# A change to a kernel

A Trainium2 kernel in raw Bass. Each change is traced through the code before it is run; then its result is given, and at the end why.

## The inputs

From the reference program:

~~~python
kernel_name = 'mk_macaron_d1_jaxref_r4_82ab8d'
~~~

The reference program's inputs, by name, type and shape:

~~~text
L0_attn_x: float32 [8, 1024, 256]
L0_attn_w_qkv: float32 [768, 256]
L0_attn_w_gated: float32 [256, 256]
L0_attn_w_proj: float32 [256, 256]
L0_attn_gn_weight: float32 [256]
L0_attn_gn_bias: float32 [256]
L0_ffn_router_w: float32 [256, 8]
L0_ffn_w1: float32 [8, 256, 1024]
L0_ffn_w2: float32 [8, 1024, 256]
L0_ffn_bias: float32 [1, 1, 256]
~~~

## The kernel

This version passes the check below. Parts that the changes do not touch are left out, as marked.

~~~python
import numpy as np
import concourse.bass as bass
from concourse import mybir
from contextlib import ExitStack
DT = mybir.dt
ALU = mybir.AluOpType
ACT = mybir.ActivationFunctionType
AX = mybir.AxisListType
P = 128
B, T, C = 8, 1024, 256
N = B * T
NT = T // P
KC = C // P
H, D = 16, 16
HH = H // KC
E, TOPK, FF = 8, 2, 1024
# ... lines 17 to 20 left out
GE = 2 * CAP // G
# ... lines 22 to 24 left out
ROWS = N + G
# ... lines 26 to 32 stand in the diff
    for name, n in CONST_COLS.items():
# ... lines 34 to 38 left out
class Count:
    def __init__(self):
        self.n, self.shift = 0, 0
    def up(self, k=1):
        self.n += k
        return self.n + self.shift
    def enter(self, i, per):
        self.per, self.start, self.shift = per, self.n, i * per
# ... lines 47 to 49 left out
def macaron_kernel(nc, x_in, w_qkv, w_gated, w_proj, gn_w, gn_b, router_w, w1, w2, f_bias,
# ... lines 51 to 53 left out
    with ctx:
        def sb(name, shape, dt=fp32, mem=ctx):
            return mem.enter_context(nc.sbuf_tensor(name, shape, dt))
# ... lines 57 to 63 left out
        K_ = {n: cst[:, a:b] for n, (a, b) in at.items()}
        ident, before, causal, headmean = (K_[n] for n in ("ident", "before", "causal", "headmean"))
        ones = sb("ones", [P, P])
        hbias = sb("hbias", [P, C])
        gnw, gnb = sb("gnw", [P, KC]), sb("gnb", [P, KC])
        rw = sb("rw", [P, KC, E])
        wTh, wTl = sb("wTh", [P, KC, 5 * C], f32r), sb("wTl", [P, KC, 5 * C], f32r)
        W_QK, W_V, W_G, W_P = 0, 2 * C, 3 * C, 4 * C
        wraw = sb("wraw", [P, 10, C])
        zrow = sb("zrow", [P, GT, C])
# ... lines 74 to 80 stand in the diff
                                   rs=sb(n + "_rs", [P, NT]), nm=sb(n + "_nm", [P, NT]))
        lnf, lnr = stats("lnf"), stats("lnr")
        gst, gmv = sb("gst", [P, KC, NT, 6]), sb("gmv", [P, KC, 2])
        gsm, gdv = sb("gsm", [P, 8, KC]), sb("gdv", [P, KC, 2 * NT])
        dl, ex, d2 = (sb(n, [P, NT, E]) for n in ("dl", "ex", "d2"))
        key = sb("key", [P, TOPK, NT, E])
        oh = sb("oh", [P, TOPK, NT, E])
# ... lines 88 to 90 left out
        red = sb("red", [P, 4, NT])
# ... lines 92 to 109 left out
            xn_odd = yb_both[:, 0:NT, :]
# ... lines 111 to 121 stand in the diff
        ygh, ygl = sb("ygh", [P, KC, T], f32r), sb("ygl", [P, KC, T], f32r)
        bank = [ctx.enter_context(nc.psum_tensor(f"bank{i}", [P, 512], fp32)) for i in range(8)]
        S0 = sems("setup", "const vec rw zero acc_z out_z xn_z slot0 slot1 rope wraw wT wTh wTl bias memset base passed")
        RN = "x x_odd lnst lnmv lnrv lnrs lnnm xn xnst trp trp_r xT xT_r sm sm_r exp link pay scat scat1 sent stored half o"
        R = [sems(f"route{r}", RN) for r in range(2)]
        F = [sems(f"ffn{r}", "w1raw w2raw w1h w1l w2h w2l tab0 tab1 tab2 tab3 xe0 xe1 xT xh xl up gelu hh hl down y add")
             for r in range(2)]
        A = sems("attn", "x lnst lnmv lnrv lnrs lnnm xn qk qk_r v v_r t t_r roped vz qkT qm "
# ... lines 130 to 138 left out
        def _(sp):
# ... lines 140 to 161 left out
            for k in range(KC):
                half = lambda v: v[k * P:(k + 1) * P].rearrange("(p a) -> p a", a=1)
# ... lines 164 to 212 left out
            def front(b):
# ... lines 214 to 235 left out
        def _(pool):
# ... lines 237 to 264 left out
            def ffn(r):
# ... lines 266 to 278 left out
                def add(p, j, end):
                    if not end:
                        held(pool, f.y, p * GE * GT + (j + 1) * GT)
                    if not (isinstance(p, int) and p == 0 and j == 0):
                        held(pool, f.add, p * (GE * GT * 16) + j * GT * 16)
                    for t in range(GT):
                        if end:
                            held(pool, f.y, p * GE * GT + j * GT + t + 1)
                        pool.indirect_dma_start(
                            out=dst, out_offset=bass.IndirectOffsetOnAxis(ap=tabu[:, j, t, 0:1], axis=0),
                            in_=yb[j % 2][:, t, :], in_offset=None, compute_op=ALU.add,
                            bounds_check=ROWS - 1, oob_is_err=True).then_inc(f.add, 16)
# ... lines 291 to 293 left out
                gather(1, [(f.tab1, 16)])
# ... lines 295 to 304 stand in the diff
                    pair(0, False, (0, 1, 2, 3))
# ... lines 306 to 313 left out
            def gn_power(b):
                held(pool, A.grv, b + 1)
                pool.tensor_tensor(gsm[:, 3, :], gsm[:, 2, :], K_["mhalf"][:, 0:KC], ALU.pow).then_inc(A.grs, 1)
            def residual_power(b):
                power(R[1], lnr, b)
            def half_bias(b, t):
                held(pool, R[1].xn, b * NT + t + 1)
                pool.tensor_tensor(xr[:, t, :], xr[:, t, :], hbias[:], ALU.add).then_inc(R[1].half, 1)
            def rotated(b, i):
                held(pool, A.qk_r, b * NT + i + 2)
                pool.tensor_tensor(qk[:, i % 2, :], rt1[:, i % 2, :], rt2[:, i % 2, :], ALU.add).then_inc(A.roped, 1)
            def first_output(b, tail):
                held(pool, A.y_r, b * NT + 2)
                if tail is not None:
                    held(pool, A.yg, tail * KC + KC)
# ... lines 329 to 336 stand in the diff
                        if i == 0:
                            gn_power(tail)
                        if sent is not None:
# ... lines 340 to 344 left out
                        if OUT_AT[i][-1:] == (NT - 1,):
                            residual_power(tail)
                    if front is not None and STATS_AT[i][-1:] == (NT - 1,):
# ... lines 348 to 353 stand in the diff
                sequence(b + 1, b, b + 2, b - 1)
# ... lines 355 to 364 left out
        def _(pe):
            pe.wait_ge(S0.const, 16)
            def route_tile(r, b, t, xn, tr_free, tr_full):
                S = R[r]
                pe.wait_ge(S.xn, b * NT + t + 1)
                tr_free(t)
                for k in range(KC):
                    last = pe.transpose(bank[1 + t % 2][:, k * P:(k + 1) * P], xn[:, t, k * P:(k + 1) * P], ident)
                last.then_inc(tr_full(t), 1)
                if t >= 2:
                    logits(S, b, t - 2)
            def counts(r, b):
                S = R[r]
                pe.wait_ge(S.link, b * LINKS + OH_LINK)
                pe.wait_ge(S.sm_r, b * 2 + 2)
                pe.matmul(bank[7][:, 0:RT * E], before, oh[:].rearrange("p k t e -> p (k t e)"), start=True, stop=True)
                pe.matmul(bank[7][:, RT * E:2 * RT * E], ones[:], oh[:].rearrange("p k t e -> p (k t e)"), start=True, stop=True)\
                    .then_inc(S.sm, 1)
            def logits(S, b, t):
                pe.wait_ge(S.xT, b * NT + t + 1)
                if t == 0:
                    pe.wait_ge(S.sm_r, b * 2 + 1)
                for k in range(KC):
                    last = pe.matmul(bank[7][:, t * E:(t + 1) * E], xrT[:, t % 4, k, :], rw[:, k, :],
                                     start=(k == 0), stop=(k == KC - 1))
                last.then_inc(S.xT_r if t < NT - 1 else S.sm, 1)
# ... lines 391 to 400 left out
            def ffn(r):
# ... lines 402 to 411 left out
                def up(j, fj, up_free):
                    if up_free is not None:
                        pe.wait_ge(f.gelu, up_free)
                    n = 0
                    for k in range(KC):
                        w = slice(fj * P, (fj + 1) * P)
                        for a, c in ((w1h, xh), (w1h, xl), (w1l, xh)):
                            last = pe.matmul(bank[fj % 2][:], a[:, k, w], c[j % 2][:, k, :], start=(n == 0), stop=(n == 5))
                            n += 1
                    last.then_inc(f.up, 1)
# ... lines 422 to 473 left out
            c1, c2 = Count(), Count()
            shared, fulls, frees = (c1, c2), (A.v, A.t), (A.v_r, A.t_r)
            def front_tile(b, t):
                pe.wait_ge(A.xn, b * NT + t + 2)
                pe.wait_ge(frees[t % 2], shared[t % 2].up())
                for k in range(KC):
                    last = pe.transpose(bank[1 + t % 2][:, k * P:(k + 1) * P], xn_f[:, t % 4, k * P:(k + 1) * P], ident)
                last.then_inc(fulls[t % 2], 1)
            def split_product(out, x_h, x_l, w_h, w_l, weights_left=False):
                n = 0
                for k in range(KC):
                    for x, w in ((x_h, w_h), (x_h, w_l), (x_l, w_h)):
                        a, c = (w, x) if weights_left else (x, w)
                        last = pe.matmul(out, a(k), c(k), start=(n == 0), stop=(n == 3 * KC - 1))
                        n += 1
# ... lines 489 to 532 stand in the diff
                    pe.wait_ge(A.ygl, b * KC + KC)
                if nth >= 2:
# ... lines 535 to 605 stand in the diff
            sequence(B - 1, B - 2, None)
            head_means(B - 1)
            head_variances(B - 1)
            for t in range(NT):
# ... lines 610 to 619 stand in the diff
            act.sem_inc(R[0].trp_r, 2)
            def normalise(S, ln, dst, src, t):
                act.activation(dst, src[:, t, :], ACT.Identity, bias=ln.nm[:, t:t + 1], scale=ln.rs[:, t:t + 1]).then_inc(S.xn, 1)
            def evac(S, b, t, tr_full, tr_read):
                tr_full(t)
                if t >= 4:
                    act.wait_ge(S.xT_r, b * (NT - 1) + t - 3)
                act.activation(xrT[:, t % 4, :, :], bank[1 + t % 2][:, 0:KC * P].rearrange("p (k x) -> p k x", k=KC), ACT.Copy)\
                    .then_inc(S.xT, 1)
                tr_read(t)
            def exponents(S, b):
                act.wait_ge(S.link, b * LINKS + EXP_LINK)
                act.activation(ex[:], dl[:], ACT.Exp).then_inc(S.exp, 1)
# ... lines 633 to 705 left out
            c1, c2 = Count(), Count()
            shared, fulls, frees = (c1, c2), (A.v, A.t), (A.v_r, A.t_r)
# ... lines 708 to 720 left out
            def values(b, i):
                act.wait_ge(A.v, c1.up())
                dst = vz[:, i % 2, :].rearrange("p (m a y) -> p m a y", a=4, y=D)[:, :, 0:4:3, :]
                act.activation(dst, bank[1][:, 0:C].rearrange("p (m a y) -> p m a y", a=2, y=D), ACT.Copy).then_inc(A.vz, 1)
                act.wait_ge(A.vz, b * NT + i + 1)
                act.sem_inc(A.v_r, 1)
            def gate(b, half, tail):
                if half == 0 and tail is not None:
                    act.wait_ge(A.gated, tail * KC + KC)
                for n, m in enumerate((1, 0)):
                    act.wait_ge(fulls[m], shared[m].up())
                    act.activation(gT[:, m, half * 512:(half + 1) * 512], bank[1 + m][:], ACT.Silu).then_inc(A.g, 1)
                    act.wait_ge(A.g, b * 4 + half * KC + n + 1)
                    act.sem_inc(frees[m], 1)
            def head_norm(b):
                act.wait_ge(A.gaff, b + 1)
                act.wait_ge(A.moved, b + 1)
# ... lines 738 to 747 stand in the diff
                    act.wait_ge(A.moved, tail + 1)
                dst = yT[:, :, i * P:(i + 1) * P] if i else y0[:]
                act.activation(dst, bank[5][:, 0:C].rearrange("p (k x) -> p k x", k=KC), ACT.Copy)\
                    .then_inc(A.y_r, 1)
            def gated_high(b):
                for k in range(KC):
                    act.wait_ge(A.gated, b * KC + k + 1)
                    act.activation(ygh[:, k, :], yg[:, k, :], ACT.Copy).then_inc(A.ygh, 1)
            def residual_norm(b, t):
                if t == 0:
# ... lines 758 to 779 stand in the diff
                        gate(b, GATE_AT.index(i), tail)
                    if tail is not None:
# ... lines 782 to 785 left out
                        if i == CHOICE_STEP:
                            exponents(R[1], tail)
# ... lines 788 to 815 stand in the diff
                if t < NT:
# ... lines 817 to 822 left out
        def _(dve):
            def tile_stats(S, ln, x, t):
                dve.bn_stats(ln.st[:, t, :], x[:, t, :]).then_inc(S.lnst, 1)
            def norm_stats(S, ln, b):
# ... lines 827 to 837 left out
            def norm_shift(S, ln, b):
                dve.wait_ge(S.lnrs, b + 1)
                dve.scalar_tensor_tensor(ln.nm[:], ln.mv[:, 0], -0.5, ln.rs[:], ALU.mult, ALU.mult).then_inc(S.lnnm, 1)
            te = [P, NT, E]
            over_t = lambda a: a.unsqueeze(1).to_broadcast(te)
            over_e = lambda a: a.unsqueeze(2).to_broadcast(te)
            def steps(S, b, before):
                n = [before]
                def did(ins):
                    ins.then_inc(S.link, 1)
                    n[0] += 1
                def after(step):
                    assert step <= n[0]
# ... lines 851 to 864 stand in the diff
                did(dve.scalar_tensor_tensor(key[:, 0], dl[:], 0.0, over_t(K_["revexp"]), ALU.is_ge, ALU.mult))
                after(3)
                did(dve.tensor_reduce(sel[:, 0, 0:NT], key[:, 0], AX.X, ALU.max))
# ... lines 868 to 877 left out
                after(9)
                did(dve.tensor_reduce(sel[:, 0, NT:RT], key[:, 1], AX.X, ALU.max))
# ... lines 880 to 885 stand in the diff
                dve.wait_ge(S.exp, b + 1)
                did(dve.tensor_reduce(red[:, 2, :], ex[:], AX.X, ALU.add))
# ... lines 888 to 895 stand in the diff
                after(OH_LINK + 1)
                did(dve.reciprocal(red[:, 3, :], red[:, 2, :]))
# ... lines 898 to 901 left out
                dve.tensor_tensor(pos[:], ahead, by_t(cnt[:]), ALU.subtract).then_inc(S.sm_r, 1)
                kt = lambda a: a.rearrange("p (k t) -> p k t", k=TOPK)
# ... lines 904 to 909 stand in the diff
                after(OH_LINK + 9)
                did(dve.tensor_tensor(base[:], base[:], scn[:, :, :, NT - 1], ALU.add))
# ... lines 912 to 915 left out
            def entries(r, b, q):
                S = R[r]
                did, after, n = steps(S, b, PLACE_LINK)
# ... lines 919 to 980 left out
            def ffn(r):
# ... lines 982 to 1024 left out
                with dve.Fori(1, NP - 1) as p:
                    pair(p, False)
# ... lines 1027 to 1033 stand in the diff
                    if t == 0:
                        dve.wait_ge(A.x, b * 16 + 16)
# ... lines 1036 to 1038 left out
            def front_low(b, t):
                dve.wait_ge(A.f, b * NT + t + 1)
                s = slice(t * P, (t + 1) * P)
                dve.tensor_tensor(xnl[:, :, s], bank[1 + t % 2][:, 0:C].rearrange("p (k x) -> p k x", k=KC), xnh[:, :, s].bitcast(fp32),
                                  ALU.subtract).then_inc(A.fl, 1)
                dve.wait_ge(A.fl, b * NT + t + 1)
                dve.sem_inc((A.v_r, A.t_r)[t % 2], 1)
            def rotate(b, i):
                dve.wait_ge(A.qk, b * NT + i + 1)
                two = lambda a: a.rearrange("p (c w) -> p c w", w=2)
                dve.tensor_tensor(rt1[:, i % 2, :], bank[0][:], rope[:, i % NT, 0, :], ALU.mult)
# ... lines 1050 to 1059 stand in the diff
                    dve.bn_stats(gst[:, k, i, :], yT[:, k, i * P:(i + 1) * P] if i else y0[:, k, :]).then_inc(A.gst, 1)
            def norm_steps(b, before):
                n = [before]
                def link(ins):
                    ins.then_inc(A.glink, 1)
                    n[0] += 1
                    dve.wait_ge(A.glink, b * GLINKS + n[0])
                return link
            def channels(b):
                link = norm_steps(b, 0)
# ... lines 1070 to 1072 left out
                dve.tensor_scalar(gmv[:, :, 0], gsm[:, 7, :], 1.0 / (2 * NT), None, ALU.mult).then_inc(A.gmv, 1)
                dve.wait_ge(A.gmv, b + 1)
                link(dve.tensor_tensor(gdv[:], part[:, :, :, 1], gmv[:, :, 0:1].to_broadcast([P, KC, 2 * NT]), ALU.subtract))
                link(dve.tensor_tensor(gdv[:], gdv[:], gdv[:], ALU.mult))
                link(dve.scalar_tensor_tensor(gdv[:], gdv[:], P / 2.0, part[:, :, :, 2], ALU.mult, ALU.add))
                dve.tensor_reduce(gmv[:, :, 1], gdv[:], AX.X, ALU.add).then_inc(A.gst2, 1)
# ... lines 1079 to 1092 stand in the diff
                link(dve.tensor_tensor(gsm[:, 4, :], gsm[:, 3, :], gnw[:], ALU.mult))
                link(dve.tensor_tensor(gsm[:, 5, :], gsm[:, 0, :], gsm[:, 4, :], ALU.mult))
                dve.tensor_tensor(gsm[:, 6, :], gnb[:], gsm[:, 5, :], ALU.subtract).then_inc(A.gaff, 1)
            def gating(b):
                for k in range(KC):
                    dve.wait_ge(A.yg, b * KC + k + 1)
                    if k == 0:
                        dve.wait_ge(A.g, b * 4 + 4)
                    dve.tensor_tensor(yg[:, k, :], yg[:, k, :], gT[:, k, :], ALU.mult).then_inc(A.gated, 1)
            def gated_low(b):
                for k in range(KC):
                    dve.wait_ge(A.ygh, b * KC + k + 1)
                    dve.tensor_tensor(ygl[:, k, :], yg[:, k, :], ygh[:, k, :].bitcast(fp32), ALU.subtract).then_inc(A.ygl, 1)
            def residual(b, t, nth):
# ... lines 1107 to 1109 left out
                dve.tensor_tensor(xr[:, t, :], xr[:, t, :], bank[3 + nth % 2][:, 0:C], ALU.add).then_inc(R[1].o, 1)
            def residual_stats(b, t):
                dve.wait_ge(R[1].o, b * NT + t + 1)
                tile_stats(R[1], lnr, xr, t)
            def residual_entries(b):
# ... lines 1115 to 1129 stand in the diff
                        norm_shift(A, lnf, front)
# ... lines 1131 to 1173 stand in the diff
                        if i == GATING_STEP:
# ... lines 1175 to 1188 left out
            for t in range(NT):
# ... lines 1190 to 1195 stand in the diff
            sequence(B - 1, B - 2, None)
# ... lines 1197 to 1207 left out
            norm_shift(R[1], lnr, B - 1)
            choices(1, B - 1)
# ... lines 1210 to 1216 stand in the diff
ROUTE_AT = ((), (), (), (), (0, 1, 2, 3), (4, 5, 6, 7), (), ())
# ... lines 1218 to 1228 stand in the diff
def shape_constants():
    p = np.arange(P)
# ... lines 1231 to 1234 left out
    def put(name, a):
        c[:, at[name][0]:at[name][1]] = a
    head = p // D
    put("ident", np.eye(P))
    put("before", p[:, None] < p[None, :])
    put("causal", p[:, None] <= p[None, :])
    same = head[:, None] == head[None, :]
# ... lines 1242 to 1248 stand in the diff
    put("slotbase", (E * CAP + np.arange(RT) // NT * (E * CAP))[None, :])
    put("mhalf", -0.5)
    put("ids", np.arange(NT)[None, :] * P + p[:, None])
    half = np.arange(0, D, 2, dtype=np.float32)
# ... lines 1253 to 1256 left out
    scale = vec[None, :] ** ((t.astype(np.float64) - T // 2) / 512.0)[:, None]
# ... lines 1258 to 1282 left out
~~~

## The check

Each version is built for the chip and then run in the instruction-level simulator with its race detector on. The run must end, and the outputs must be finite and agree with the reference within bounds. A version can fail by a data race, a semaphore race, a deadlock, NaN or inf, wrong values, a read of memory that it has not written, or a refusal by the build. The simulator fills memory that was never written with NaN and refuses most reads of bytes that still belong to an earlier tile.

## Change 1, to the kernel above

~~~diff
--- before.py
+++ after.py
@@ -26,7 +26,7 @@
 EPS = 1e-5
 BIG = 1.0e6
 RT = TOPK * NT
-CONST_COLS = dict(ident=P, before=P, causal=P, headmean=P, stateblk=C, headsel=HH, decay=KC,
+CONST_COLS = dict(ident=P, before=P, causal=P, headmean=P, stateblk=C, pairsel=2, decay=KC,
                   revexp=E, restart=RT * E, slotbase=RT, mhalf=RT, ids=NT)
 def const_at():
     at, out = 0, {}
@@ -74,7 +74,7 @@
         xb = sb("xb", [P, NT, C])
         xr = sb("xr", [P, NT, C])
         xn_r = sb("xn_r", [P, NT, C])
-        xrT = sb("xrT", [P, 4, KC, P])
+        xrT = sb("xrT", [P, NT, KC, P])
         vz = sb("vz", [P, 2, H * 2 * D])
         def stats(n):
             return Names(st=sb(n + "_st", [P, NT, 6]), mv=sb(n + "_mv", [P, 5, NT]), rv=sb(n + "_rv", [P, NT]),
@@ -111,11 +111,11 @@
         rope = sb("rope", [P, NT, 2, 2 * C])
         xnh, xnl = sb("xnh", [P, KC, T], f32r), sb("xnl", [P, KC, T], f32r)
         qk = sb("qk", [P, 2, 2 * C])
-        qkT = sb("qkT", [P, 2 * KC, P])
-        qm = sb("qm", [P, KC, HH, P])
-        aw = sb("aw", [P, 4, 4, P])
+        qkT = sb("qkT", [P, 2, 2 * KC, P])
+        qm = sb("qm", [P, 2, KC, 2, P])
+        aw = sb("aw", [P, 4, KC, 2, P])
         rt1, rt2 = sb("rt1", [P, 2, 2 * C]), sb("rt2", [P, 2, 2 * C])
-        state, stmp = sb("state", [P, KC, P]), sb("stmp", [P, KC, P])
+        state, stmp = sb("state", [P, 2, KC, P]), sb("stmp", [P, KC, P])
         xn_f = sb("xn_f", [P, 4, C])
         gT, yT, yg = sb("gT", [P, KC, T]), sb("yT", [P, KC, T]), sb("yg", [P, KC, T])
         y0 = sb("y0", [P, KC, P])
@@ -295,10 +295,10 @@
                 gather(2, [(f.tab2, 16), (f.xT, 1)])
                 def pair(p, last, late):
                     for j in range(GE):
+                        add(p, j, last and j == GE - 1)
                         g3 = j + 3
                         if not (last and g3 >= GE):
                             gather(g3 % GE, [(tabs[g3 % GE], p * 16 + 16 * (g3 // GE) + 16), (f.xT, p * GE + j + 2)])
-                        add(p, j, last and j == GE - 1)
                         if late and late[j] is not None:
                             scatter(r, late[j], late[j] if r == 0 else 0, SECOND)
                 if r == 0:
@@ -329,8 +329,8 @@
                 pool.tensor_copy(yT[:, :, 0:P], y0[:]).then_inc(A.moved, 1)
             def sequence(b, tail, front, sent):
                 for i in range(NT):
-                    if i + 1 < NT or front is not None:
-                        rotated(b, i + 1)
+                    if i + 2 < NT or front is not None:
+                        rotated(b, i + 2)
                     if i == 1:
                         first_output(b, tail)
                     if tail is not None:
@@ -348,6 +348,7 @@
                         power(A, lnf, front)
             power(A, lnf, 0)
             rotated(0, 0)
+            rotated(0, 1)
             sequence(0, None, 1, None)
             sequence(1, 0, 2, None)
             with pool.Fori(1, B - 2) as b:
@@ -489,44 +490,64 @@
                 return last
             def w_parts(first, n):
                 return (lambda k: wTh[:, k, first:first + n]), (lambda k: wTl[:, k, first:first + n])
+            def tile_parts(i):
+                s = slice(i % NT * P, (i % NT + 1) * P)
+                return (lambda k: xnh[:, k, s]), (lambda k: xnl[:, k, s])
             def project(b, i):
-                s = slice(i % NT * P, (i % NT + 1) * P)
-                x_parts = (lambda k: xnh[:, k, s]), (lambda k: xnl[:, k, s])
                 pe.wait_ge(A.fl, b * NT + i + 1)
                 pe.wait_ge(A.qk_r, b * NT + i + 1)
-                split_product(bank[0][:], *x_parts, *w_parts(W_QK, 2 * C)).then_inc(A.qk, 1)
+                split_product(bank[0][:], *tile_parts(i), *w_parts(W_QK, 2 * C)).then_inc(A.qk, 1)
+            def project_values(b, i):
+                pe.wait_ge(A.fl, b * NT + i + 1)
                 pe.wait_ge(A.v_r, c1.up())
-                split_product(bank[1][:, 0:C], *x_parts, *w_parts(W_V, C)).then_inc(A.v, 1)
+                split_product(bank[1][:, 0:C], *tile_parts(i), *w_parts(W_V, C)).then_inc(A.v, 1)
             def gate(half):
                 s = slice(half * 512, (half + 1) * 512)
                 x_parts = (lambda k: xnh[:, k, s]), (lambda k: xnl[:, k, s])
                 for m in (1, 0):
                     pe.wait_ge(frees[m], shared[m].up())
                     split_product(bank[1 + m][:], *x_parts, *w_parts(W_G + m * P, P), True).then_inc(fulls[m], 1)
-            def scores(b, i, q):
-                half, four = q % 2, q // 2
-                if half == 0:
-                    pe.wait_ge(A.qm, (b * NT + i) * 2 + four + 1)
-                pe.wait_ge(A.aw, (b * NT + i) * 4 + q + 1)
-                pe.matmul(bank[3 + half][:], qkT[:, KC + half, :], qm[:, half, four * 4:four * 4 + 4, :].rearrange("p m x -> p (m x)"),
-                          start=True, stop=True).then_inc(A.sc, 1)
-            def attend(b, i, q):
-                half, four = q % 2, q // 2
-                pe.wait_ge(A.aw, (b * NT + i) * 4 + q + 3)
-                for m in (0, 2, 1, 3):
-                    h = half * HH + four * 4 + m
-                    r = 32 * ((four * 4 + m) // 2)
-                    last = pe.matmul(bank[5][r:r + 32, half * P:(half + 1) * P], vz[:, i % 2, h * 32:(h + 1) * 32],
-                                     aw[:, q, m, :], start=False, stop=(m % 2 == 1), skip_group_check=True)
-                if q == 3:
-                    last.then_inc(A.y, 1)
+            def scores(b, i):
+                pe.wait_ge(A.qm, b * NT + i + 1)
+                for half in range(KC):
+                    for r in range(4):
+                        rows = slice(r * 32, (r + 1) * 32)
+                        last = pe.matmul(bank[SCORE_BANKS[r]][:, half * 2 * P:(half + 1) * 2 * P], qkT[rows, i % 2, KC + half, :],
+                                         qm[rows, i % 2, half, :, :].rearrange("p m x -> p (m x)"), start=True, stop=True)
+                        if half == KC - 1:
+                            last.then_inc(A.sc, 1)
+            def memory(b, i):
+                pe.wait_ge(A.stt, b * NT + i + 1)
+                pe.wait_ge(A.st_r, b * NT + i + 2)
+                for k in range(KC):
+                    pe.matmul(bank[5][:, k * P:(k + 1) * P], state[:, i % 2, k, :], qkT[:, i % 2, k, :],
+                              start=(k == 0), stop=False, skip_group_check=True)
+            def attend(b, i):
+                pe.wait_ge(A.aw, (b * NT + i) * 4 + 4)
+                for half in range(KC):
+                    for par in range(2):
+                        for r in range(4):
+                            h = half * HH + r * 2 + par
+                            last = pe.matmul(bank[5][r * 32:(r + 1) * 32, half * P:(half + 1) * P], vz[:, i % 2, h * 32:(h + 1) * 32],
+                                             aw[:, r, half, par, :], start=False, stop=(par == 1), skip_group_check=True)
+                last.then_inc(A.y, 1)
+            def new_state(b, i):
+                pe.wait_ge(A.vz, b * NT + i + 1)
+                pe.wait_ge(A.st_r, b * NT + i + 1)
+                pe.wait_ge(A.y_r, b * NT + i + 1)
+                for k in range(KC):
+                    v = vz[:, i % 2, k * HH * 32:(k + 1) * HH * 32].rearrange("p (m x) -> p m x", x=64)
+                    v = v.rearrange("p m (a y) -> p m a y", y=16)[:, :, 0:4:3, :]
+                    last = pe.matmul(bank[5][:, (2 + k) * P:(3 + k) * P], qk[:, i % 2, C + k * P:C + (k + 1) * P], v, start=True, stop=True)
+                last.then_inc(A.st, 1)
             def head_means(b):
                 pe.wait_ge(A.gmv, b + 1)
-                pe.wait_ge(R[1].sm_r, b * 2 + 1)
-                pe.matmul(bank[7][:, 0:KC], headmean, gmv[:, :, 0], start=True, stop=True).then_inc(A.gs, 1)
+                pe.wait_ge(A.v_r, c1.up())
+                pe.matmul(bank[1][:, 0:KC], headmean, gmv[:, :, 0], start=True, stop=True).then_inc(A.gs, 1)
             def head_variances(b):
                 pe.wait_ge(A.gs_r, b + 1)
-                pe.matmul(bank[7][:, 0:KC], headmean, gsm[:, 1, :], start=True, stop=True).then_inc(A.gs, 1)
+                pe.wait_ge(A.v_r, c1.up())
+                pe.matmul(bank[1][:, 0:KC], headmean, gsm[:, 1, :], start=True, stop=True).then_inc(A.gs, 1)
             def out_tile(b, t, nth):
                 s = slice(t * P, (t + 1) * P)
                 if t == 0:
@@ -535,71 +556,77 @@
                     pe.wait_ge(R[1].o, b * NT + t - 1)
                 split_product(bank[3 + nth % 2][:, 0:C], lambda k: ygh[:, k, s], lambda k: ygl[:, k, s], *w_parts(W_P, C)).then_inc(A.out, 1)
             def residual_route(b, t):
-                if t == 0:
-                    pe.wait_ge(A.grv, b + 1)
-                route_tile(1, b, t, xn_r, lambda t: pe.wait_ge(frees[t % 2], shared[t % 2].up()), lambda t: fulls[t % 2])
+                pe.wait_ge(R[1].xn, b * NT + t + 1)
+                pe.wait_ge(frees[t % 2], shared[t % 2].up())
+                for k in range(KC):
+                    last = pe.transpose(bank[1 + t % 2][:, k * P:(k + 1) * P], xn_r[:, t, k * P:(k + 1) * P], ident)
+                last.then_inc(fulls[t % 2], 1)
+            def residual_logits(b):
+                pe.wait_ge(R[1].xT, b * NT + NT)
+                pe.wait_ge(A.v_r, c1.up())
+                for t in range(NT):
+                    for k in range(KC):
+                        last = pe.matmul(bank[1][:, t * E:(t + 1) * E], xrT[:, t, k, :], rw[:, k, :], start=(k == 0), stop=(k == KC - 1))
+                last.then_inc(R[1].sm, 1)
+            def residual_counts(b):
+                pe.wait_ge(R[1].link, b * LINKS + OH_LINK)
+                pe.wait_ge(A.v_r, c1.up())
+                flat = oh[:].rearrange("p k t e -> p (k t e)")
+                pe.matmul(bank[1][:, 0:RT * E], before, flat, start=True, stop=True)
+                pe.matmul(bank[1][:, RT * E:2 * RT * E], ones[:], flat, start=True, stop=True).then_inc(R[1].sm, 1)
             def turn(b, i):
                 pe.wait_ge(A.roped, b * NT + i + 1)
                 pe.wait_ge(A.t_r, c2.up())
                 for n in range(2 * KC):
                     last = pe.transpose(bank[2][:, n * P:(n + 1) * P], qk[:, i % 2, n * P:(n + 1) * P], ident)
                 last.then_inc(A.t, 1)
+            def tiles_between(tail, front, i, n):
+                for kind, t in fillers(tail, front, i, n):
+                    if kind == "route":
+                        residual_route(tail, t)
+                    else:
+                        front_tile(front, t)
             def sequence(b, tail, front):
                 for i in range(NT):
-                    more = i + 1 < NT or front is not None
-                    if more:
-                        project(b, i + 1)
-                    if tail is not None and i == 1:
-                        head_variances(tail)
+                    if tail is not None:
+                        if i == 1:
+                            head_variances(tail)
+                        if i == CHOICE_STEP:
+                            residual_logits(tail)
+                        if OUT_AT[i]:
+                            for n, t in enumerate(OUT_AT[i]):
+                                out_tile(tail, t, n)
+                            pe.wait_ge(R[1].o, tail * NT + OUT_AT[i][-1] + 1)
+                    scores(b, i)
+                    if i + 1 < NT or front is not None:
+                        turn(b, i + 1)
+                    new_state(b, i)
+                    if i + 1 < NT or front is not None:
+                        project_values(b, i + 1)
+                    if i + 2 < NT or front is not None:
+                        project(b, i + 2)
                     if i in GATE_AT:
                         gate(GATE_AT.index(i))
-                    pe.wait_ge(A.vz, b * NT + i + 1)
-                    pe.wait_ge(A.st_r, b * NT + i + 1)
-                    for k in range(KC):
-                        v = vz[:, i % 2, k * HH * 32:(k + 1) * HH * 32].rearrange("p (m x) -> p m x", x=64)
-                        v = v.rearrange("p m (a y) -> p m a y", y=16)[:, :, 0:4:3, :]
-                        last = pe.matmul(bank[6][:, k * P:(k + 1) * P], qk[:, i % 2, C + k * P:C + (k + 1) * P], v, start=True, stop=True)
-                    last.then_inc(A.st, 1)
-                    if tail is not None and OUT_AT[i]:
-                        for n, t in enumerate(OUT_AT[i]):
-                            out_tile(tail, t, n)
-                        pe.wait_ge(R[1].o, tail * NT + OUT_AT[i][-1] + 1)
-                    scores(b, i, 0)
-                    scores(b, i, 1)
-                    pe.wait_ge(A.stt, b * NT + i + 1)
-                    pe.wait_ge(A.y_r, b * NT + i + 1)
-                    for k in range(KC):
-                        last = pe.matmul(bank[5][:, k * P:(k + 1) * P], state[:, k, :], qkT[:, k, :],
-                                         start=(k == 0), stop=False, skip_group_check=True)
+                    tiles_between(tail, front, i, 0)
                     if tail is not None and i == 0:
                         head_means(tail)
+                    memory(b, i)
+                    tiles_between(tail, front, i, 1)
+                    attend(b, i)
                     if tail is not None and i == CHOICE_STEP:
-                        counts(1, tail)
-                    for q in range(4):
-                        if more and q == (3 if ROUTE_AT[i] or FRONT_AT[i] else 2):
-                            turn(b, i + 1)
-                        attend(b, i, q)
-                        if q < 2:
-                            scores(b, i, q + 2)
-                        if tail is not None:
-                            for t in behind(ROUTE_AT[i], q):
-                                residual_route(tail, t)
-                        if front is not None:
-                            for t in behind(FRONT_AT[i], q):
-                                front_tile(front, t)
-                    if tail is not None:
-                        if ROUTE_AT[i][-1:] == (NT - 1,):
-                            for t in range(NT - 2, NT):
-                                logits(R[1], tail, t)
+                        residual_counts(tail)
+                    tiles_between(tail, front, i, 2)
             pe.wait_ge(F[0].y, NG * GT)
             for t in range(NT):
                 front_tile(0, t)
             project(0, 0)
+            project_values(0, 0)
+            project(0, 1)
             turn(0, 0)
             sequence(0, None, 1)
             with pe.Fori(0, B - 2) as i:
-                for c in shared:
-                    c.enter(i, BANK_USES)
+                for c, uses in zip(shared, BANK_USES):
+                    c.enter(i, uses)
                 sequence(i + 1, i, i + 2)
             for c in shared:
                 c.leave(B - 2)
@@ -610,10 +637,9 @@
                 out_tile(B - 1, t, t)
             for t in range(NT):
                 residual_route(B - 1, t)
-            for t in range(NT - 2, NT):
-                logits(R[1], B - 1, t)
-            counts(1, B - 1)
-            pe.wait_ge(R[1].sm_r, 2 * B + 1)
+            residual_logits(B - 1)
+            residual_counts(B - 1)
+            pe.wait_ge(A.v_r, c1.up())
             ffn(1)
         @block.scalar
         def _(act):
@@ -738,10 +764,16 @@
                 for k in range(KC):
                     act.activation(yg[:, k, :], yT[:, k, :], ACT.Identity, bias=gsm[:, 6, k:k + 1], scale=gsm[:, 4, k:k + 1])\
                         .then_inc(A.yg, 1)
-            def queries(four):
-                for m in range(4 * four, 4 * four + 4):
-                    last = act.activation(qm[:, :, m, :], qkT[:, 0:KC, :], ACT.Copy, scale=K_["headsel"][:, m:m + 1])
+            def queries(b, i):
+                act.wait_ge(A.t, c2.up())
+                full = bank[2][:].rearrange("p (n x) -> p n x", x=P)
+                act.activation(qkT[:, i % 2, :, :], full, ACT.Copy).then_inc(A.qkT, 1)
+                for par in range(2):
+                    last = act.activation(qm[:, i % 2, :, par, :], full[:, 0:KC, :], ACT.Copy, scale=K_["pairsel"][:, par:par + 1])
                 last.then_inc(A.qm, 1)
+                act.wait_ge(A.qkT, b * NT + i + 1)
+                act.wait_ge(A.qm, b * NT + i + 1)
+                act.sem_inc(A.t_r, 1)
             def output(b, i, tail=None):
                 act.wait_ge(A.y, b * NT + i + 1)
                 if i == 0 and tail is not None:
@@ -758,22 +790,24 @@
                     act.wait_ge(R[1].lnnm, b + 1)
                 normalise(R[1], lnr, xn_r[:, t, :], xr, t)
             def residual_evac(b, t):
-                evac(R[1], b, t, lambda t: act.wait_ge(fulls[t % 2], shared[t % 2].up()),
-                     lambda t: (act.wait_ge(R[1].xT, b * NT + t + 1), act.sem_inc(frees[t % 2], 1)))
+                act.wait_ge(fulls[t % 2], shared[t % 2].up())
+                act.activation(xrT[:, t, :, :], bank[1 + t % 2][:, 0:KC * P].rearrange("p (k x) -> p k x", k=KC), ACT.Copy)\
+                    .then_inc(R[1].xT, 1)
+                act.wait_ge(R[1].xT, b * NT + t + 1)
+                act.sem_inc(frees[t % 2], 1)
+            def small_use():
+                c1.up()
             def sequence(b, tail, front):
                 for i in range(NT):
-                    act.wait_ge(A.t, c2.up())
-                    act.activation(qkT[:, :, :], bank[2][:].rearrange("p (n x) -> p n x", x=P), ACT.Copy).then_inc(A.qkT, 1)
-                    act.wait_ge(A.qkT, b * NT + i + 1)
-                    act.sem_inc(A.t_r, 1)
-                    queries(0)
                     if i:
                         output(b, i - 1, tail)
                     elif tail is not None:
                         output(tail, NT - 1)
+                    if tail is not None and i in (1, CHOICE_STEP):
+                        small_use()
                     if i + 1 < NT or front is not None:
+                        queries(b, i + 1)
                         values(b, i + 1)
-                    queries(1)
                     if tail is not None and i == 1:
                         head_norm(tail)
                     if i in GATE_AT:
@@ -788,28 +822,32 @@
                     if front is not None:
                         for t in FRONT_AT[i]:
                             front_norm(front, t)
-                    for q in range(3):
-                        if tail is not None:
-                            for t in behind(ROUTE_AT[i], q):
+                    for n in range(3):
+                        for kind, t in fillers(tail, front, i, n):
+                            if kind == "route":
                                 residual_evac(tail, t)
-                        if front is not None:
-                            for t in behind(FRONT_AT[i], q):
+                            else:
                                 front_evac(front, t)
+                        if tail is not None and (i, n) in ((0, 0), (CHOICE_STEP, 1)):
+                            small_use()
             for t in range(NT + 2):
                 if t < NT:
                     front_norm(0, t)
                 if t >= 2:
                     front_evac(0, t - 2)
             values(0, 0)
+            queries(0, 0)
             sequence(0, None, 1)
             with act.Fori(0, B - 2) as i:
-                for c in shared:
-                    c.enter(i, BANK_USES)
+                for c, uses in zip(shared, BANK_USES):
+                    c.enter(i, uses)
                 sequence(i + 1, i, i + 2)
             for c in shared:
                 c.leave(B - 2)
             sequence(B - 1, B - 2, None)
             output(B - 1, NT - 1)
+            small_use()
+            small_use()
             head_norm(B - 1)
             gated_high(B - 1)
             for t in range(NT + 1):
@@ -851,14 +889,9 @@
                     dve.wait_ge(S.link, b * LINKS + step)
                 return did, after, n
             def choices(r, b):
+                read_logits(r, b)
                 S = R[r]
-                did, after, n = steps(S, b, 0)
-                logit = bank[7][:, 0:NT * E].rearrange("p (t e) -> p t e", e=E)
-                dve.wait_ge(S.sm, b * 2 + 1)
-                did(dve.tensor_reduce(red[:, 0, :], logit, AX.X, ALU.max))
-                after(1)
-                dve.tensor_tensor(dl[:], logit, over_e(red[:, 0, :]), ALU.subtract).then_inc(S.sm_r, 1)
-                dve.wait_ge(S.sm_r, b * 2 + 2)
+                did, after, n = steps(S, b, 1)
                 did(dve.tensor_scalar(dl[:], dl[:], -87.0, None, ALU.max))
                 assert n[0] == EXP_LINK
                 after(2)
@@ -880,6 +913,17 @@
                 after(10)
                 did(dve.tensor_tensor(oh[:, 1], key[:, 1], over_e(sel[:, 0, NT:RT]), ALU.is_equal))
                 assert n[0] == OH_LINK
+            def read_logits(r, b):
+                S = R[r]
+                did, after, n = steps(S, b, 0)
+                logit = bank[SMALL_BANK[r]][:, 0:NT * E].rearrange("p (t e) -> p t e", e=E)
+                dve.wait_ge(S.sm, b * 2 + 1)
+                did(dve.tensor_reduce(red[:, 0, :], logit, AX.X, ALU.max))
+                after(1)
+                dve.tensor_tensor(dl[:], logit, over_e(red[:, 0, :]), ALU.subtract).then_inc(S.sm_r, 1)
+                dve.wait_ge(S.sm_r, b * 2 + 2)
+                if r == 1:
+                    dve.sem_inc(A.v_r, 1)
             def places(r, b):
                 S = R[r]
                 did, after, n = steps(S, b, OH_LINK)
@@ -888,8 +932,8 @@
                 after(OH_LINK)
                 did(dve.tensor_tensor(key[:], oh[:], ex[:].unsqueeze(1).to_broadcast([P, TOPK, NT, E]), ALU.mult))
                 dve.wait_ge(S.sm, b * 2 + 2)
-                ahead = bank[7][:, 0:RT * E].rearrange("p (k t e) -> p k t e", k=TOPK, t=NT)
-                whole = bank[7][:, RT * E:2 * RT * E].rearrange("p (k t e) -> p k t e", k=TOPK, t=NT)
+                ahead = bank[SMALL_BANK[r]][:, 0:RT * E].rearrange("p (k t e) -> p k t e", k=TOPK, t=NT)
+                whole = bank[SMALL_BANK[r]][:, RT * E:2 * RT * E].rearrange("p (k t e) -> p k t e", k=TOPK, t=NT)
                 flat = lambda a: a.rearrange("p k e t -> p (k e t)")
                 by_t = lambda a: a.rearrange("p k e t -> p k t e")
                 did(dve.tensor_copy(by_t(cnt[:]), whole))
@@ -904,6 +948,8 @@
                 after(OH_LINK + 6)
                 did(dve.tensor_tensor(kt(sel[:, 2, :]), kt(sel[:, 1, :]), red[:, 3, :].unsqueeze(1).to_broadcast([P, TOPK, NT]), ALU.mult))
                 dve.wait_ge(S.sm_r, b * 2 + 3)
+                if r == 1:
+                    dve.sem_inc(A.v_r, 1)
                 did(dve.tensor_tensor(pos[:], pos[:], by_t(scn[:]), ALU.add))
                 after(OH_LINK + 8)
                 did(dve.tensor_tensor(pos[:], pos[:], base[:].unsqueeze(2).to_broadcast([P, TOPK, NT, E]), ALU.add))
@@ -1027,7 +1073,6 @@
                 pair(NP - 1, True)
             ffn(0)
             dve.sem_inc(A.qk_r, 1)
-            dve.sem_inc(A.aw, 2)
             dve.sem_inc(A.st_r, 1)
             def front_stats(b, tiles):
                 for t in tiles:
@@ -1050,10 +1095,22 @@
                 dve.tensor_tensor(two(rt2[:, i % 2, :])[:, :, 0], two(bank[0][:])[:, :, 1], two(rope[:, i % NT, 1, :])[:, :, 0], ALU.mult)
                 dve.tensor_tensor(two(rt2[:, i % 2, :])[:, :, 1], two(bank[0][:])[:, :, 0], two(rope[:, i % NT, 1, :])[:, :, 1], ALU.mult)\
                     .then_inc(A.qk_r, 1)
-            def mask(b, i, q):
-                dve.wait_ge(A.sc, (b * NT + i) * 4 + q + 1)
-                dve.tensor_tensor(aw[:, q], bank[3 + q % 2][:].rearrange("p (m x) -> p m x", m=4),
+            def mask(b, i, r):
+                dve.wait_ge(A.sc, (b * NT + i) * 4 + r + 1)
+                dve.tensor_tensor(aw[:, r].rearrange("p h m x -> p (h m) x"), bank[SCORE_BANKS[r]][:].rearrange("p (m x) -> p m x", m=4),
                                   causal.unsqueeze(1).to_broadcast([P, 4, P]), ALU.mult).then_inc(A.aw, 1)
+            def carry(b, i):
+                nb = b * NT + i
+                dve.wait_ge(A.st, nb + 1)
+                dve.tensor_tensor(stmp[:], bank[5][:, C:2 * C].rearrange("p (k x) -> p k x", k=KC),
+                                  K_["stateblk"].rearrange("p (k x) -> p k x", k=KC), ALU.mult).then_inc(A.st_r, 1)
+                dve.wait_ge(A.st_r, nb + 2)
+                if i + 1 < NT:
+                    dve.wait_ge(A.stt, nb + 1)
+                    for k in range(KC):
+                        last = dve.scalar_tensor_tensor(state[:, (i + 1) % 2, k, :], state[:, i % 2, k, :], K_["decay"][:, k:k + 1],
+                                                        stmp[:, k, :], ALU.mult, ALU.add)
+                    last.then_inc(A.stt, 1)
             def channel_stats(b, i):
                 dve.wait_ge(A.y_r, b * NT + i + 2)
                 for k in range(KC):
@@ -1079,14 +1136,17 @@
             def about_head(b):
                 link = norm_steps(b, 4)
                 dve.wait_ge(A.gs, b * 2 + 1)
-                link(dve.tensor_copy(gsm[:, 0, :], bank[7][:, 0:KC]))
+                link(dve.tensor_copy(gsm[:, 0, :], bank[1][:, 0:KC]))
+                dve.sem_inc(A.v_r, 1)
                 link(dve.tensor_tensor(gsm[:, 1, :], gmv[:, :, 0], gsm[:, 0, :], ALU.subtract))
                 link(dve.tensor_tensor(gsm[:, 1, :], gsm[:, 1, :], gsm[:, 1, :], ALU.mult))
                 dve.wait_ge(A.gst2, b + 1)
                 dve.scalar_tensor_tensor(gsm[:, 1, :], gmv[:, :, 1], 1.0 / T, gsm[:, 1, :], ALU.mult, ALU.add).then_inc(A.gs_r, 1)
             def head_variance(b):
                 dve.wait_ge(A.gs, b * 2 + 2)
-                dve.tensor_scalar(gsm[:, 2, :], bank[7][:, 0:KC], EPS, None, ALU.add).then_inc(A.grv, 1)
+                dve.tensor_scalar(gsm[:, 2, :], bank[1][:, 0:KC], EPS, None, ALU.add).then_inc(A.grv, 1)
+                dve.wait_ge(A.grv, b + 1)
+                dve.sem_inc(A.v_r, 1)
             def affine(b):
                 link = norm_steps(b, 7)
                 dve.wait_ge(A.grs, b + 1)
@@ -1115,15 +1175,16 @@
                 entries(1, b, 0)
                 dve.wait_ge(R[1].xnst, b * 16 + 16)
             def sequence(b, tail, front):
-                dve.memset(state[:], 0.0).then_inc(A.state0, 1)
+                dve.memset(state[:, 0], 0.0).then_inc(A.state0, 1)
                 dve.wait_ge(A.state0, b + 1)
                 dve.sem_inc(A.stt, 1)
                 for i in range(NT):
-                    nb = b * NT + i
                     if tail is not None:
                         if i == 0:
                             channel_stats(tail, NT - 1)
                             channels(tail)
+                        if i == 1:
+                            head_variance(tail)
                         if i == CHOICE_STEP:
                             choices(1, tail)
                     if front is not None and FRONT_AT[i][:1] == (0,):
@@ -1131,43 +1192,24 @@
                     if tail is not None:
                         for n, t in enumerate(OUT_AT[i]):
                             residual(tail, t, n)
-                    if i + 1 < NT or front is not None:
-                        rotate(b, i + 1)
-                    if tail is not None:
-                        if i == 1:
-                            head_variance(tail)
-                    mask(b, i, 0)
-                    mask(b, i, 1)
+                    for r in range(4):
+                        mask(b, i, r)
+                    carry(b, i)
+                    if i + 2 < NT or front is not None:
+                        rotate(b, i + 2)
                     if tail is not None:
                         if i == 1:
                             affine(tail)
                         if NORM_AT[i][:1] == (0,):
                             norm_shift(R[1], lnr, tail)
-                        for t in OUT_AT[i][:4]:
+                        for t in OUT_AT[i]:
                             residual_stats(tail, t)
-                    mask(b, i, 2)
-                    if tail is not None:
-                        for t in OUT_AT[i][4:]:
-                            residual_stats(tail, t)
-                    if front is not None:
-                        for t in behind(FRONT_AT[i], 0):
-                            front_low(front, t)
-                    mask(b, i, 3)
-                    if front is not None:
-                        for t in behind(FRONT_AT[i], 1) + behind(FRONT_AT[i], 2):
-                            front_low(front, t)
-                    if tail is not None and OUT_AT[i][-1:] == (NT - 1,):
-                        norm_stats(R[1], lnr, tail)
-                    dve.wait_ge(A.st, nb + 1)
-                    dve.tensor_tensor(stmp[:], bank[6][:, 0:C].rearrange("p (k x) -> p k x", k=KC),
-                                      K_["stateblk"].rearrange("p (k x) -> p k x", k=KC), ALU.mult).then_inc(A.st_r, 1)
-                    dve.wait_ge(A.st_r, nb + 2)
-                    if i + 1 < NT:
-                        dve.wait_ge(A.stt, nb + 1)
-                        for k in range(KC):
-                            last = dve.scalar_tensor_tensor(state[:, k, :], state[:, k, :], K_["decay"][:, k:k + 1], stmp[:, k, :],
-                                                            ALU.mult, ALU.add)
-                        last.then_inc(A.stt, 1)
+                        if OUT_AT[i][-1:] == (NT - 1,):
+                            norm_stats(R[1], lnr, tail)
+                    for n in range(3):
+                        for kind, t in fillers(tail, front, i, n):
+                            if kind == "front":
+                                front_low(front, t)
                     if tail is not None:
                         if i == 0:
                             about_head(tail)
@@ -1190,6 +1232,7 @@
                 front_low(0, t)
             dve.wait_ge(S0.rope, NT * 16)
             rotate(0, 0)
+            rotate(0, 1)
             sequence(0, None, 1)
             with dve.Fori(0, B - 2) as i:
                 sequence(i + 1, i, i + 2)
@@ -1210,7 +1253,9 @@
             places(1, B - 1)
             residual_entries(B - 1)
             ffn(1)
-GATE_AT = (5, 6)
+SCORE_BANKS = (3, 4, 6, 7)
+SMALL_BANK = (7, 1)
+GATE_AT = (2, 4)
 GATING_STEP = 1
 OUT_AT = ((), (), (), tuple(range(NT)), (), (), (), ())
 NORM_AT = ((), (), (), (), (0, 1, 2, 3, 4, 5), (6, 7), (), ())
@@ -1218,11 +1263,14 @@
 BIAS_AT = ((), (), (), (), (), (0, 1, 2, 3), (4, 5, 6, 7), ())
 CHOICE_STEP = 6
 SENT_AT = ((), (0, 1, 2), (3, 4, 5), (6, 7, 8), (9, 10, 11), (12, 13, 14, 15), (), ())
-STATS_AT = ((0, 1, 2, 3), (), (), (), (4, 5, 6, 7), (), (), ())
-FRONT_AT = ((), (), (), (), (), (), (0, 1, 2, 3), (4, 5, 6, 7))
-def behind(tiles, q):
-    return tiles[2 * q:2 * q + 2]
-BANK_USES = NT + 2 + NT // 2 + NT // 2
+STATS_AT = ((0, 1, 2, 3), (), (4, 5, 6, 7), (), (), (), (), ())
+FRONT_AT = ((), (), (), (), (), (0,), (1, 2, 3, 4), (5, 6, 7))
+def fillers(tail, front, i, n):
+    tiles = [("route", t) for t in ROUTE_AT[i] if tail is not None]
+    tiles += [("front", t) for t in FRONT_AT[i] if front is not None]
+    return (tiles[0:2], tiles[2:3], tiles[3:])[n]
+SMALL_USES = 4
+BANK_USES = (NT + 2 + NT // 2 + NT // 2 + SMALL_USES, NT + 2 + NT // 2 + NT // 2)
 EXP_LINK, OH_LINK, PLACE_LINK, LINKS = 2, 11, 23, 30
 GLINKS = 9
 LN_STEPS = 5
@@ -1242,7 +1290,7 @@
     put("headmean", same / D)
     decay = np.stack([gamma[k * HH + head] ** P for k in range(KC)], 1)
     put("stateblk", np.concatenate([same * decay[:, k:k + 1] for k in range(KC)], 1))
-    put("headsel", head[:, None] == np.arange(HH)[None, :])
+    put("pairsel", head[:, None] % 2 == np.arange(2)[None, :])
     put("decay", decay)
     put("revexp", (E - np.arange(E))[None, :])
     put("restart", (np.arange(RT * E) % NT != 0)[None, :])
~~~

### Trace

1. Hunks in order.
- Constants: `headsel` (8 columns) becomes `pairsel` (2).
- Buffers: `xrT` 4 to NT slots; `qkT`, `state` doubled; `qm` is [P,2,KC,2,P]; `aw` reshaped.
- Pool: `add` moves ahead of `gather` in `pair`; `rotated` runs two tiles ahead.
- PE: `project` is split. Scores use four 32-row tiles into banks 3, 4, 6, 7. The state product moves from bank 6 to bank 5 columns C:2C. Head means, head variances, route-1 logits and counts move from bank 7 to bank 1 under `A.v_r`/`c1`.
- **ACT:** `queries` reads bank 2 directly; `small_use()` is added; `residual_evac` no longer cycles xrT.
- DVE: `read_logits`, four masks, `carry`; extra `sem_inc(A.v_r, 1)`; the initial `A.aw` increment of 2 is gone.
- Schedules: `GATE_AT`, `STATS_AT`, `FRONT_AT`, `fillers`, and `BANK_USES` as a pair.

2. Space, per partition: xrT +4096 B, qkT +2048, state +1024, qm 8192 to 4096 = -4096, constants -24. Net is +3048 B. The total cannot be formed from the printed lines, so nothing is concluded from it.

3. Scores. Does the 32-row contraction pick the right head? Rows 32r..32r+31 hold heads 2r and 2r+1; `pairsel` keeps `head % 2 == par`, and `attend` uses `h = half * HH + r * 2 + par`. The bank layout (half, par, x) matches `aw[:, r]`. Could row tiles collide in a bank? The Trainium skill's PSUM page forbids different row tiles in one bank at the same time; r=0..3 go to banks 3, 4, 6, 7, one each. Start partitions 0/32/64/96 are legal tile positions. Closed by `bank[SCORE_BANKS[r]]`.

4. The removed `A.aw` +2. `attend(b,i)` waits for `(b*NT+i)*4+4`, which is exactly four masks per tile. For b=0, i=0 that is 4; i=7 gives 32. `scores(i+1)` follows `attend(i)` on PE, so banks 3, 4, 6, 7 are already read. `out_tile` at step 3 is likewise behind `attend(2)`, and PE waits on `R[1].o` before the next scores.

5. Bank 5 now holds y and the state product. Does `start=True` in `new_state` destroy y? Order per tile is `new_state(i)`, `memory(i)`, `attend(i)`. `new_state` waits `A.y_r >= nb+1`, so ACT has read y(i-1). `memory` waits `A.st_r >= nb+2`: one initial increment plus `carry(nb)`, so DVE has left the bank. `memory` k=0 clears the bits, k=1 overwrites, `attend` adds. No engine collision and no lost sum.

6. Double buffers. `carry(i)` writes `state[(i+1)%2]`, last read by `memory(i-1)`; it waits for `A.st` of `new_state(i)`, behind that read on PE, where matmuls complete in order. `queries(i)` rewrites qkT/qm slot i%2 after `A.t` of `turn(i)`, which is behind `scores(i-2)`, `memory(i-2)` and `scores(i-1)`. `rotated(i+2)` overwrites qk slot i%2 only after `rotate(i+2)`, which DVE issues after `carry(i)` has waited for `new_state(i)`, the last reader. The same chain protects rt1/rt2.

7. Front tiles at steps 5, 6, 7. `project(b,8)` at step 6 needs tile 0's `A.fl`, lowered at step 5; `project(b,9)` at step 7 needs tile 1, done at step 6. Tile 7 of xnh is rewritten at step 7, after `project_values(b,7)` at step 6. `fillers` deals four tiles as 2,1,1 and three as 2,1,0, covering all. xn_f slots at step 6 are 1,2,3,0, with tile 0 already evacuated.

8. `read_logits` makes link 1, `choices` continues from `steps(S, b, 1)` and reaches 2 = `EXP_LINK`. Closed. Moving `add` before `gather` leaves gathers 0, 1 and 2 already issued, so the y that `add(j)` waits on has its input; the ffn bodies are left out and nothing further is claimed.

9. Bank 1 accounting. There are two semaphores: `A.v` (full, counted up by PE) and `A.v_r` (free, counted up by the reader). PE uses `c1.up()` as threshold on `A.v_r`; ACT uses its own `c1.up()` as threshold on `A.v`: `act.wait_ge(A.v, c1.up())`. The free side: small uses are released by DVE in `about_head`, `head_variance`, `read_logits`, `places`, so PE's count over 22 uses per sequence is fed. What feeds the full side for the four small uses?
- `head_means` and `head_variances`: `.then_inc(A.gs, 1)`.
- `residual_logits` and `residual_counts`: `then_inc(R[1].sm, 1)`.
None raises `A.v`. Yet ACT's `small_use()` is `c1.up()`, advancing the threshold that ACT compares with `A.v`.

10. By hand. Prologue on bank 1: front tiles 0, 2, 4, 6 give 4, and `project_values(0,0)` makes 5. `sequence(0, None, 1)` has no tail: 8 values, 2 gates, 4 front tiles, so `A.v` = 19 and ACT's count is 19. `act.Fori` i=0 is `sequence(1, 0, 2)`, shift 0.
- Step 0: PE `project_values(1,1)` makes `A.v` 20; ACT `values(1,1)` waits for 20 and passes. PE `head_means(0)` raises only `A.gs`. ACT at (0,0) calls `small_use()`: count 21.
- Step 1: PE `head_variances(0)` raises only `A.gs`. ACT calls `small_use()`: count 22. PE `project_values(1,2)` makes `A.v` 21. ACT `values(1,2)` waits for `A.v >= 23`.

11. Can two more `A.v` increments arrive? PE's next bank-1 use is `project_values(1,3)` in step 2. Its threshold on PE's `c1`: 19 + head_means, head_variances and values(1,1), values(1,2) = 23 earlier uses, so it waits for `A.v_r >= 24`. Releases are the initial 1, which the first threshold needs, + 19 + values(1,1) + two DVE increments = 23. The 24th is `act.sem_inc(A.v_r, 1)` at the end of `values(1,2)`, where ACT is stuck. The gate at step 2 comes after `project_values` on PE, and the front fillers come later still. ACT waits on PE and PE on ACT.

12. Could a left-out line raise `A.v`? All four new small users and the DVE readers are printed. The old code counted only uses whose full signal PE itself raises, so unchanged lines have no reason to supply these. The loop shift does not help: `enter` adds `i * per` with per = 22, while `A.v` rises 18 per sequence, so the gap would widen.

13. Ranking. No race or wrong value was found in sequence 0, where no tail exists. The mismatch in step 10 is independent of timing and is met in step 1 of the first loop trip. The forecast is a hang with ACT at `wait_ge(A.v, 23)` and PE at `wait_ge(A.v_r, 24)`. What remains open is the unseen SBUF total and the group check on bank 5.

Verdict before the run: it deadlocks (chance of passing: 4 in 100).

### Result

The version deadlocked.

~~~text
DeadlockException: Deadlock detected!
simulate(): machine quiescent with 6 timeline(s) still parked — deadlock:
  Core 0: ACT waits for PE, PE waits for ACT.
  The program has branches, so an instruction said to be still to come may never run.
  Core 0: ACT is stuck at I-10837 (Activation, kernel.py:750): attn_v (Sem219) is 21 and must be >= 23. PE I-5928 (Matmult, kernel.py:488) adds 1 on each pass of its loop, and PE is stuck in that loop at I-6060; 34 more instructions would add to it.
  Core 0: PE is stuck at I-6060 (EventSemaphore, just before kernel.py:541): attn_vz (Sem224) is 10 and must be >= 11. ACT I-10815 (Activation, kernel.py:750) adds 1 on each pass of its loop, and ACT is stuck in that loop at I-10837; 14 more instructions would add to it.
  Core 0: PL is stuck at I-1682 (EventSemaphore, just before kernel.py:329): attn_yg (Sem246) is 0 and must be >= 2. ACT I-10842 (Activation, kernel.py:765) would add 1, but comes 3 instructions after I-10837, where ACT is stuck; 5 more instructions would add to it.
  Core 0: DVE is stuck at I-15875 (FusedRegOps, just before kernel.py:1161): attn_yg (Sem246) is 0 and must be >= 1. ACT I-10842 (Activation, kernel.py:765) would add 1, but comes 3 instructions after I-10837, where ACT is stuck; 5 more instructions would add to it.
  Core 0: SP is stuck at I-399 (DMACopy, kernel.py:147): route1_xn (Sem149) is 0 and must be >= 8. ACT I-10947 (Activation, kernel.py:648) would add 1, but comes 56 instructions after I-10837, where ACT is stuck; 23 more instructions would add to it.
~~~

## Trying a fix

Steps 9 and 10: ACT line 750 needs `attn_v` 23, has 21; PE stops earlier than step 11 says, in `new_state`, `attn_vz` 10 of 11. ACT must count only `A.v` raises, 18 per pass. Likely hidden: `residual_counts` blocks `front_tile` 4, while DVE awaits that tile before `places`.

~~~diff
--- before.py
+++ after.py
@@ -614,7 +614,7 @@
                     tiles_between(tail, front, i, 1)
                     attend(b, i)
+                    tiles_between(tail, front, i, 2)
                     if tail is not None and i == CHOICE_STEP:
                         residual_counts(tail)
-                    tiles_between(tail, front, i, 2)
             pe.wait_ge(F[0].y, NG * GT)
             for t in range(NT):
@@ -796,6 +796,4 @@
                 act.wait_ge(R[1].xT, b * NT + t + 1)
                 act.sem_inc(frees[t % 2], 1)
-            def small_use():
-                c1.up()
             def sequence(b, tail, front):
                 for i in range(NT):
@@ -804,6 +802,4 @@
                     elif tail is not None:
                         output(tail, NT - 1)
-                    if tail is not None and i in (1, CHOICE_STEP):
-                        small_use()
                     if i + 1 < NT or front is not None:
                         queries(b, i + 1)
@@ -829,6 +825,4 @@
                             else:
                                 front_evac(front, t)
-                        if tail is not None and (i, n) in ((0, 0), (CHOICE_STEP, 1)):
-                            small_use()
             for t in range(NT + 2):
                 if t < NT:
@@ -840,6 +834,6 @@
             sequence(0, None, 1)
             with act.Fori(0, B - 2) as i:
-                for c, uses in zip(shared, BANK_USES):
-                    c.enter(i, uses)
+                for c in shared:
+                    c.enter(i, BANK_USES[1])
                 sequence(i + 1, i, i + 2)
             for c in shared:
@@ -847,6 +841,4 @@
             sequence(B - 1, B - 2, None)
             output(B - 1, NT - 1)
-            small_use()
-            small_use()
             head_norm(B - 1)
             gated_high(B - 1)
~~~

ACT's bank 1 count becomes 8 values, 2 gates, 4 route and 4 front tiles, equal to the 18 raises of `A.v`; PE keeps 22 because DVE raises `A.v_r` for the other four. With the counts after the last filler, `front_low` of tile 4 no longer waits behind `places`. The risks are the left-out position of `places`, the left-out `leave`, and an unseen race in the later steps. No buffer grows. Chance of passing: 77 in 100.

The patched version failed with a data race.

~~~text
RaceCondition: Single-core race (core 0)
WRITE(yT) without proper synchronization with prior op READ(yT) which is Activation instruction #950, but this WRITE is only synchronized with Activation instructions through #949.
Prior Instruction I-10836 : ACT Activation wait:S[attn_moved]>=R[Activation_tmp_10801] out=[dt.float32@yg_set:[[2048, 128], [1, 1024]]] in=[dt.float32@yT_set:[[2048, 128], [1, 1024]], dt.float32@gsm_set+12:[[16, 128], [1, 1]], dt.float32@gsm_set+8:[[16, 128], [1, 1]], 0] func=ActivationFunctionType.Identity  update:S[attn_yg]++1
Current Instruction I-10839 : ACT Activation wait:S[attn_y]>=R[Activation_tmp_10805] out=[dt.float32@yT_set+128:[[2048, 128], [1024, 2], [1, 128]]] in=[dt.float32@bank5_set:[[512, 128], [1, 256]], 0, 1, 0] func=ActivationFunctionType.Copy  update:S[attn_y_r]++1
~~~

### A second try, on top of the first

The deadlock of the first try is gone; a race that it hid now shows. The prior operation, I-10836, is the first `Identity` of `head_norm` in step 1, which reads `yT`; the current one, I-10839, is `output(b, 1, tail)` of step 2, which writes `yT` from column 128. Both run on ACT, and the write, its wait on `attn_y` included, is synchronized only with ACT instructions through #949, not with #950. Before the change, step 2 began with the `qkT` copy and ACT's wait on `A.qkT`, an own instruction behind `head_norm`; then came `output`. The change moved that work into `queries`, behind `output`. A repair must make ACT wait for both readers of `yT`: `A.yg` at `tail * KC + KC`, the count that `first_output` and `gating` already use. The write in `output` is the place; the later slices follow it.

~~~diff
--- before.py
+++ after.py
@@ -779,4 +779,6 @@
                 if i == 0 and tail is not None:
                     act.wait_ge(A.moved, tail + 1)
+                if i == 1 and tail is not None:
+                    act.wait_ge(A.yg, tail * KC + KC)
                 dst = yT[:, :, i * P:(i + 1) * P] if i else y0[:]
                 act.activation(dst, bank[5][:, 0:C].rearrange("p (k x) -> p k x", k=KC), ACT.Copy)\
~~~

ACT raises `A.yg` twice in `head_norm(tail)` in step 1, before `output(b, 1, tail)` in step 2, so the wait is met by ACT's own earlier work and cannot close a cycle. At `i == 0`, `output` writes `y0`, and that write stays guarded by `A.moved`. Step 3 onward was never reached, nor the place of `places` proved, so a further race in the route or the front tiles is the main risk. No buffer or counter changes. Chance of passing: 76 in 100.

The patched version passed the check.

The run confirms that the recount and the added `A.yg` wait together pass the check; the patched version was not run on a chip. Both found faults are cured. The deadlock that the second try calls that of the first try was change 1's; the first try removed it. Moving `residual_counts` behind the last fillers was tested only with the rest and rests on a guess at where `places` stands, so its need is unproven; it gives up issuing the counts before front tile 4. The `A.yg` wait could also end `head_norm`.

## Why change 1 failed

The deciding rule comes from the code: a threshold may count only increments of the semaphore it is compared with. Before the change the small products used bank 7 under their own semaphores, so every use of bank 1 raised `A.v` and one count served both sides. Now DVE frees four of them through `A.v_r`, which concerns PE's count alone. The code's arithmetic is independent of timing, so a chip would hang too (not run).

The second fault has its own rule, from the race message: between two compute instructions of one engine, issuing a write behind a read of the same bytes does not order the two; a wait on an increment of that read, or of a later compute instruction of the engine, does. The waits between `head_norm` and the next `output` concern `attn_y`, which vouches for nothing so recent on ACT. The message shows missing order, not wrong data.

The trace in hindsight. Steps 9 and 10 decided the deadlock; their counts agree with the message.

Steps 11 and 13 misplace PE: "PE at `wait_ge(A.v_r, 24)`" is false. `new_state(b, i)` comes before `project_values(b, i + 1)`, so PE parks earlier. The 24 and the 23 releases counted in step 11 are right, but PE does not reach that wait.

Step 6 checked the double buffers but not `yT`, whose order against `head_norm` had hung on the moved `qkT` copy; the race showed once the deadlock was gone. Step 13's statement about sequence 0 is untouched, since this race needs a tail.

Step 12 reasoned about unseen lines; the message settles that nothing else had raised `A.v` by then. The SBUF total and the group check on bank 5, left open in step 13, refused neither the failing version nor the patched version.

To carry over. When a shared PSUM bank gains uses read by another engine, recount each side's threshold against the increments of the semaphore it actually waits on, including the per-trip loop shift. To name where each engine parks, walk its waits in issue order. When a change moves an instruction with its wait, look for every later access that the wait had also ordered.
